# Moving the second-bias residual add and the GELU low-half split from VectorE to GpSimd

A Trainium2 kernel in raw Bass, reviewed for correctness before it was run.

## The reference

~~~python
import numpy as np
import jax
import jax.numpy as jnp
def _softmax(x, axis=-1):
    return jax.nn.softmax(x, axis=axis)
def _gelu(x):
    return jax.nn.gelu(x, approximate=True)
def _silu(x):
    return jax.nn.silu(x)
def _sigmoid(x):
    return jax.nn.sigmoid(x)
def _layernorm(x, axis=-1, eps=1e-05):
    m = jnp.mean(x, axis=axis, keepdims=True)
    v = jnp.var(x, axis=axis, keepdims=True)
    return (x - m) / jnp.sqrt(v + eps)
def _scatter_add(tgt, idx, src, axis=0):
    return tgt.at[idx].add(src)
def _segment_sum(src, seg, n):
    return jax.ops.segment_sum(src, seg, n)
kernel_name = 'mk_seq_preln_d1_jaxref_r4_f8d974'
def setup_inputs(seed: int=0):
    np.random.seed(seed)
    _w = jnp.asarray
    def _L0_attn_setup():
        import jax, jax.numpy as jnp
        import numpy as np
        D_MODEL = 256
        N_HEADS = 16
        HEAD_DIM = 64
        RANK = 8
        RIDGE_EPS = 0.0001
        SCALE = 0.125
        POWER_K = 2
        CHUNK = 128
        DECAY_ALPHA = 0.9
        LN_EPS = 1e-05
        def _layernorm(x, g, b):
            mu = jnp.mean(x, axis=-1, keepdims=True)
            var = jnp.mean(jnp.square(x - mu), axis=-1, keepdims=True)
            return (x - mu) * jax.lax.rsqrt(var + LN_EPS) * g + b
        def _ska_per_lane(q, k, v):
            Dh = q.shape[-1]
            I = jnp.eye(Dh, dtype=q.dtype)
            U0 = I[:, :RANK]
            def step(S, qkv):
                Qc, Kc, Vc = qkv
                G = Kc.T @ Kc + RIDGE_EPS * I
                W = jnp.linalg.solve(G, Kc.T @ Vc)
                U = U0
                for _ in range(POWER_K):
                    U, _ = jnp.linalg.qr(W @ U)
                Wr = U @ (U.T @ W)
                S_new = DECAY_ALPHA * S + Wr
                out = SCALE * (Qc @ S_new)
                return (S_new, out)
            S0 = jnp.zeros((Dh, Dh), dtype=q.dtype)
            _, outs = jax.lax.scan(step, S0, (q, k, v))
            return outs
        def _ska_block(x, ln_g, ln_b, Wq, Wk, Wv, Wo):
            B, S, _ = x.shape
            N = S // CHUNK
            xn = _layernorm(x, ln_g, ln_b)
            def to_lanes(W):
                h = xn @ W
                h = h.reshape(B, S, N_HEADS, HEAD_DIM)
                h = jnp.transpose(h, (0, 2, 1, 3))
                return h.reshape(B * N_HEADS, N, CHUNK, HEAD_DIM)
            q, k, v = (to_lanes(Wq), to_lanes(Wk), to_lanes(Wv))
            o = jax.vmap(_ska_per_lane)(q, k, v)
            o = o.reshape(B, N_HEADS, S, HEAD_DIM)
            o = jnp.transpose(o, (0, 2, 1, 3)).reshape(B, S, N_HEADS * HEAD_DIM)
            return x + o @ Wo
        key = jax.random.key(seed)
        ks = jax.random.split(key, 5)
        B, S = (2, 1024)
        x = jax.random.normal(ks[0], (B, S, D_MODEL), dtype=jnp.float32)
        w_std = 0.02
        Wq = jax.random.normal(ks[1], (D_MODEL, N_HEADS * HEAD_DIM), dtype=jnp.float32) * w_std
        Wk = jax.random.normal(ks[2], (D_MODEL, N_HEADS * HEAD_DIM), dtype=jnp.float32) * w_std
        Wv = jax.random.normal(ks[3], (D_MODEL, N_HEADS * HEAD_DIM), dtype=jnp.float32) * w_std
        Wo = jax.random.normal(ks[4], (N_HEADS * HEAD_DIM, D_MODEL), dtype=jnp.float32) * w_std
        ln_g = jnp.ones((D_MODEL,), dtype=jnp.float32)
        ln_b = jnp.zeros((D_MODEL,), dtype=jnp.float32)
        return {'x': x, 'ln_g': ln_g, 'ln_b': ln_b, 'Wq': Wq, 'Wk': Wk, 'Wv': Wv, 'Wo': Wo}
    _L0_attn_in = _L0_attn_setup()
    def _L0_ffn_setup():
        import jax, jax.numpy as jnp
        import numpy as np
        def _binarize(w):
            alpha = jax.lax.stop_gradient(jnp.mean(jnp.abs(w), axis=1, keepdims=True))
            bw = alpha * jnp.sign(w)
            return w + jax.lax.stop_gradient(bw - w)
        key = jax.random.key(seed)
        k1, k2, k3, k4, k5 = jax.random.split(key, 5)
        D, H = (256, 1024)
        x = jax.random.normal(k1, (64, 196, D), dtype=jnp.float32)
        w1 = jax.random.normal(k2, (H, D), dtype=jnp.float32) * 0.02
        b1 = jax.random.normal(k3, (H,), dtype=jnp.float32) * 0.02
        w2 = jax.random.normal(k4, (D, H), dtype=jnp.float32) * 0.02
        b2 = jax.random.normal(k5, (D,), dtype=jnp.float32) * 0.02
        return {'x': x, 'w1': w1, 'b1': b1, 'w2': w2, 'b2': b2}
    _L0_ffn_in = _L0_ffn_setup()
    _d = {'L0_attn_x': _L0_attn_in['x'], 'L0_attn_ln_g': _L0_attn_in['ln_g'], 'L0_attn_ln_b': _L0_attn_in['ln_b'], 'L0_attn_Wq': _L0_attn_in['Wq'], 'L0_attn_Wk': _L0_attn_in['Wk'], 'L0_attn_Wv': _L0_attn_in['Wv'], 'L0_attn_Wo': _L0_attn_in['Wo'], 'L0_ffn_w1': _L0_ffn_in['w1'], 'L0_ffn_b1': _L0_ffn_in['b1'], 'L0_ffn_w2': _L0_ffn_in['w2'], 'L0_ffn_b2': _L0_ffn_in['b2']}
    _x0 = _d['L0_attn_x']
    _d['L0_attn_x'] = jax.random.normal(jax.random.fold_in(jax.random.key(seed), 1), (4, 1024, 256), dtype=_x0.dtype)
    del _x0
    return _d
def reference(L0_attn_x, L0_attn_ln_g, L0_attn_ln_b, L0_attn_Wq, L0_attn_Wk, L0_attn_Wv, L0_attn_Wo, L0_ffn_w1, L0_ffn_b1, L0_ffn_w2, L0_ffn_b2):
    def _L0_attn_ref(x, ln_g, ln_b, Wq, Wk, Wv, Wo):
        import jax, jax.numpy as jnp
        import numpy as np
        D_MODEL = 256
        N_HEADS = 16
        HEAD_DIM = 64
        RANK = 8
        RIDGE_EPS = 0.0001
        SCALE = 0.125
        POWER_K = 2
        CHUNK = 128
        DECAY_ALPHA = 0.9
        LN_EPS = 1e-05
        def _layernorm(x, g, b):
            mu = jnp.mean(x, axis=-1, keepdims=True)
            var = jnp.mean(jnp.square(x - mu), axis=-1, keepdims=True)
            return (x - mu) * jax.lax.rsqrt(var + LN_EPS) * g + b
        def _ska_per_lane(q, k, v):
            Dh = q.shape[-1]
            I = jnp.eye(Dh, dtype=q.dtype)
            U0 = I[:, :RANK]
            def step(S, qkv):
                Qc, Kc, Vc = qkv
                G = Kc.T @ Kc + RIDGE_EPS * I
                W = jnp.linalg.solve(G, Kc.T @ Vc)
                U = U0
                for _ in range(POWER_K):
                    U, _ = jnp.linalg.qr(W @ U)
                Wr = U @ (U.T @ W)
                S_new = DECAY_ALPHA * S + Wr
                out = SCALE * (Qc @ S_new)
                return (S_new, out)
            S0 = jnp.zeros((Dh, Dh), dtype=q.dtype)
            _, outs = jax.lax.scan(step, S0, (q, k, v))
            return outs
        def _ska_block(x, ln_g, ln_b, Wq, Wk, Wv, Wo):
            B, S, _ = x.shape
            N = S // CHUNK
            xn = _layernorm(x, ln_g, ln_b)
            def to_lanes(W):
                h = xn @ W
                h = h.reshape(B, S, N_HEADS, HEAD_DIM)
                h = jnp.transpose(h, (0, 2, 1, 3))
                return h.reshape(B * N_HEADS, N, CHUNK, HEAD_DIM)
            q, k, v = (to_lanes(Wq), to_lanes(Wk), to_lanes(Wv))
            o = jax.vmap(_ska_per_lane)(q, k, v)
            o = o.reshape(B, N_HEADS, S, HEAD_DIM)
            o = jnp.transpose(o, (0, 2, 1, 3)).reshape(B, S, N_HEADS * HEAD_DIM)
            return x + o @ Wo
        return _ska_block(x, ln_g, ln_b, Wq, Wk, Wv, Wo)
    def _L0_ffn_ref(x, w1, b1, w2, b2):
        import jax, jax.numpy as jnp
        import numpy as np
        def _binarize(w):
            alpha = jax.lax.stop_gradient(jnp.mean(jnp.abs(w), axis=1, keepdims=True))
            bw = alpha * jnp.sign(w)
            return w + jax.lax.stop_gradient(bw - w)
        bw1 = _binarize(w1)
        h = jnp.einsum('bsd,hd->bsh', x, bw1) + b1
        h = jax.nn.gelu(h, approximate=False)
        bw2 = _binarize(w2)
        out = jnp.einsum('bsh,dh->bsd', h, bw2) + b2
        return out
    x = L0_attn_x
    x = x + _L0_attn_ref(_layernorm(x, axis=-1), L0_attn_ln_g, L0_attn_ln_b, L0_attn_Wq, L0_attn_Wk, L0_attn_Wv, L0_attn_Wo)
    x = x + _L0_ffn_ref(_layernorm(x, axis=-1), L0_ffn_w1, L0_ffn_b1, L0_ffn_w2, L0_ffn_b2)
    return x
_drawn_inputs = setup_inputs
def setup_inputs(seed=0):
    import zlib
    import numpy as np
    out = dict(_drawn_inputs(seed))
    spreads = {'L0_attn_ln_g': (1.0, 0.6), 'L0_attn_ln_b': (0.0, 0.8)}
    factors = {'L0_attn_Wq': 3.131,
     'L0_attn_Wk': 3.151,
     'L0_attn_Wv': 3.149,
     'L0_attn_Wo': 3.145,
     'L0_ffn_b1': 21.832,
     'L0_ffn_b2': 5.819}
    for name, (base, spread) in spreads.items():
        noise = np.random.default_rng([zlib.crc32(name.encode()), seed]).standard_normal(out[name].shape)
        drawn = base * np.exp(spread * noise) if base else spread * noise
        out[name] = jnp.asarray(drawn.astype(out[name].dtype))
    for name, factor in factors.items():
        out[name] = (out[name] * factor).astype(out[name].dtype)
    return out
~~~

## The kernel before

This version passed the check below.

Parts that the change does not touch are left out, as marked.

~~~python
from contextlib import ExitStack
import concourse.bass as bass
from concourse import mybir
P = 128
ALU = mybir.AluOpType
ACT = mybir.ActivationFunctionType
AX = mybir.AxisListType
F32 = mybir.dt.float32
F16 = mybir.dt.float16
BATCH, SEQ, DM = 4, 1024, 256
HEADS, HD, RANK = 16, 64, 8
CHUNK = P
CPB = SEQ // CHUNK
NCH = BATCH * CPB
PAIRS = HEADS // 2
QUADS = 4
KT = DM // P
HALF = HD // 2
FF = 1024
FT = FF // P
BANK = 512
NBANKS = 8
RIDGE, LN_EPS, SCALE, DECAY = 1e-4, 1e-5, 0.125, 0.9
GROUPS = (1, 3) + (4,) * 7
FIRST = tuple(sum(GROUPS[:g]) for g in range(len(GROUPS)))
TURNS = tuple(range(NCH))
BANKS = dict(T=1, K=2, V=2, Q=2, G=2, FT=2, FB=1, SP=1, SX=1, SV=1, S=1, U=2, W=2, Y=2, YT=1, Z=2,
             NZ=1, WRA=2, WRB=2, OT=2, WO=1, Y3=1, HID=2, OUT=1)
PE_WEIGHT = dict(T=.25, K=3.45, V=3.45, Q=3.6, G=1.8, FT=.9, FB=.4, SP=.6, SX=.7, SV=.9, S=.5, U=.5, W=1.1, Y=.4, YT=.4,
                 Z=.4, NZ=.4, WRA=.4, WRB=.4, OT=1., WO=3.5, Y3=.3, HID=1.9, OUT=1.9)
ACT_WEIGHT = dict(T=.9, K=1.2, V=1.2, Q=1.2, G=1.2, FT=1.2, FB=.5, SP=.5, SX=1.8, SV=.6, S=.3, U=1.3, W=1.2, Y=.5, YT=.3,
                  Z=.6, NZ=.4, OT=1.2, Y3=.7, GE0=2.5, GE1=2.5)
DVE_WEIGHT = dict(WRA=.5, WRB=.5, WO=1.9, X3=1.3, LO0=.75, LO1=.75, OUT=.95)
SIDE_EVERY = 1.7
FFN_PIECES = 11
def pivot_weight(t):
    return .6 + .0021 * HALF * (HALF - 1 - t)
def plan():
    order, where, before = [], {}, {}
    held = [None] * NBANKS
    taken = [0] * NBANKS
    free = [0.0] * NBANKS
    now = dict(pe=22.0, act=22.0, dve=100.0)
    open_at = dict()
    staged, sweep_order, pivots = [], [], {}
    waiting = [(0, b) for b in range(BATCH)]
    small_at, spread_at, small_done = {}, {}, {}
    gram_at, schur_at, solve_at = {}, {}, {}
    def advance_dve():
        while True:
            for b, t in list(small_at.items()):
                if t <= now["pe"]:
                    del small_at[b]
                    order.append(("SML", b))
                    order.append(("MSTORE", b))
                    now["dve"] = max(now["dve"], t) + 8.0
                    spread_at[b] = now["dve"] + 3.0
            for b, t in list(spread_at.items()):
                if t <= now["pe"]:
                    del spread_at[b]
                    order.append(("MI", b))
                    small_done[b] = now["pe"] + 4.0
            ripe = [s for s in waiting if (gram_at, open_at)[s[0]].get(s[1], 1e9) <= now["pe"]]
            if ripe and len(staged) < 2:
                s = max(ripe, key=lambda s: (s[0], -s[1]))
                waiting.remove(s)
                sweep_order.append(s)
                j = len(sweep_order) - 1
                order.append(("SLOAD", j))
                staged.append((j, now["pe"] + 6.0))
                pivots[j] = 0
            if not staged:
# ... lines 73 to 90 left out
    def put(step, c):
        order.append((step, c))
        if step in BANKS:
# ... lines 94 to 100 left out
            if step in ACT_WEIGHT:
                now["act"] = max(now["act"], now["pe"] + .2) + ACT_WEIGHT[step]
                end = now["act"] + .2
            elif step == "HID":
                end = 1e9
            else:
# ... lines 107 to 117 left out
    SCHUR = ("SP", "SX", "SV")
# ... lines 119 to 134 left out
    SOLVE = ("S", "U", "W", "Y", "YT", "Z")
# ... lines 136 to 231 left out
ORDER, SWEEPS, WHERE, BEFORE = plan()
def build(nc, x, ln_g, ln_b, Wq, Wk, Wv, Wo, w1, b1, w2, b2, out):
    x_chunks = x.rearrange("b s d -> (b s) d").rearrange("(c p) d -> p c d", p=P)
    out_chunks = out.rearrange("b s d -> (b s) d").rearrange("(c p) d -> c p d", p=P)
    def scratch(name, shape):
        return nc.dram_tensor(name, shape, F32, kind="Internal").ap()
# ... lines 238 to 245 left out
    with ExitStack() as ctx:
        def sb(name, shape, dt=F32):
            return ctx.enter_context(nc.sbuf_tensor(name, shape, dt))
        def sem(name):
            return ctx.enter_context(nc.semaphore(name))
        psum = ctx.enter_context(nc.psum_tensor("psum", [P, NBANKS * BANK], F32))
# ... lines 252 to 362 left out
        block = ctx.enter_context(nc.Block())
        def wait(eng, s, value):
            if value > 0:
                eng.wait_ge(s, value)
        def is_filled(step, c):
            k, n = WHERE[step, c]
            return filled[k], n + 1
        def is_drained(step, c):
            k, n = WHERE[step, c]
            return drained[k], n + 1
# ... lines 373 to 389 left out
        J = {s: j for j, s in enumerate(SWEEPS)}
        SWEEP_DMAS = (1, 4)
        PIV = 3
        PER_SWEEP = 1 + PIV * (HALF - 1) + 1
        @block.sync
        def _(sp):
# ... lines 396 to 409 left out
            sp.dma_start(b1c[:], b1.rearrange("(t p) -> p t", p=P), allow_slow_non_contiguous=True).then_inc(b1_loaded, 16)
            sp.dma_start(b2r[:], b2.rearrange("(a d) -> a d", a=1).broadcast_to([P, DM])).then_inc(b2_loaded, 16)
            def load_schur(c):
                b, n = c // CPB, c % 4
# ... lines 414 to 448 left out
            def load_factors(r):
                c = TURNS[r]
                wait(sp, f_stored[c % 2], 16 * (c // 2 + 1))
                if r >= 3:
                    sp.wait_ge(*is_filled("WRB", r - 3))
                sp.dma_start(fl[:, r % 3], f_d[c]).then_inc(fac_loaded[r % 3], 16)
            def load_residual(r):
# ... lines 456 to 458 left out
                if r >= 2:
                    sp.wait_ge(*is_drained("WO", r - 2))
                sp.dma_start(resl[:, r % 2], res_d[TURNS[r]]).then_inc(res_loaded[r % 2], 16)
            for step, c in ORDER:
                if step == "G":
                    sp.wait_ge(*is_drained("G", c))
                    sp.dma_start(gc_d[c].rearrange("h r n -> r h n"), gc[:, c % 2]).then_inc(gc_stored[c % 2], 16)
                elif step == "LC":
                    load_schur(c)
                elif step == "SX":
                    sp.wait_ge(*is_drained("SX", c))
                    sp.dma_start(r_d[c], pt[:, c % 2]).then_inc(r_stored[c % 2], 16)
                elif step == "SV":
                    sp.wait_ge(*is_drained("SV", c))
                    sp.dma_start(sv_d[c], sv[:, c % 2]).then_inc(sv_stored[c % 2], 16)
                elif step == "LS":
                    load_solve(c)
                elif step == "Z":
                    sp.wait_ge(*is_drained("Z", c))
                    sp.dma_start(f_d[c], fac[:, c % 2]).then_inc(f_stored[c % 2], 16)
                elif step == "LF":
# ... lines 480 to 487 left out
                elif step == "OUT":
                    sp.wait_ge(o_done, c + 1)
                    sp.dma_start(out_chunks[TURNS[c]], yo[:, c % 2]).then_inc(out_stored[c % 2], 16)
            for n in range(2):
                sp.wait_ge(out_stored[n], 16 * NCH // 2)
        @block.gpsimd
        def _(pool):
            def load_x(g):
                pool.dma_start(xg[:, g % 2, 0:GROUPS[g]], x_chunks[:, FIRST[g]:FIRST[g] + GROUPS[g]]
                               ).then_inc(x_loaded[g % 2], 16)
            load_x(0)
            load_x(1)
            nc.gpsimd.memset(half_neg[:], -0.5).then_inc(consts_ready, 1)
            nc.gpsimd.memset(ident[:], 0.0).then_inc(eye_ready, 1)
            pool.wait_ge(eye_ready, 1)
            nc.gpsimd.affine_select(out=ident[:], in_=ident[:], compare_op=ALU.not_equal, fill=1.0, base=0,
                                    pattern=[[-1, P]], channel_multiplier=1).then_inc(eye_ready, 1)
            pool.wait_ge(consts_ready, 1)
            for g, size in enumerate(GROUPS):
                pool.wait_ge(veps_ready, 2 * g + 1)
                nc.gpsimd.tensor_tensor(rstd[:, 0:size], veps[:, 0:size], half_neg[:, 0:size], ALU.pow).then_inc(rstd_ready, 1)
                pool.wait_ge(veps_ready, 2 * g + 2)
                nc.gpsimd.tensor_tensor(rstd2[:, 0:size], veps2[:, 0:size], half_neg[:, 0:size], ALU.pow
                                        ).then_inc(rstd_ready, 1)
                pool.wait_ge(res_ready, g + 1)
                if g + 2 < len(GROUPS):
                    load_x(g + 2)
                pool.dma_start(res_d[FIRST[g]:FIRST[g] + size].rearrange("k p d -> p k d"), lng[:, g % 2, 0:size]
                               ).then_inc(res_stored[g % 2], 16)
                if g == 2:
                    nc.gpsimd.memset(ones[:], 1.0).then_inc(consts_ready, 1)
                if g == 3:
                    nc.gpsimd.memset(rr[:], 0.0).then_inc(cleared, 1)
                if g == 4:
                    nc.gpsimd.memset(lt[:], 0.0).then_inc(cleared, 1)
            def load_sweep(j):
                which, b = SWEEPS[j]
                if j >= 2:
                    pool.wait_ge(sweep_stored[j - 2], 16)
                else:
                    for n in range(2):
                        pool.wait_ge(res_stored[n], 16 * len(GROUPS[n::2]))
                buf = work[:, j % 2]
                nc.gpsimd.memset(buf[:, :, HALF:HD], 0.0).then_inc(work_cleared, 1)
                pool.wait_ge(work_cleared, 2 * j + 1)
                eye = sweep_mem[:, HALF * HD * (j % 2) + HALF:HALF * HD * (j % 2 + 1):HD + 1]
                nc.gpsimd.memset(eye, 1.0).then_inc(work_cleared, 1)
                if which == 0:
                    for n in range(2):
                        pool.wait_ge(gc_stored[n], 16 * CPB // 2 * (b + 1))
                    src = gc_d[CPB * b:CPB * (b + 1), :, :, 0:HALF].rearrange("c h (s r) n -> (c h s) r n", s=2)[:, 0:HALF]
                    pool.dma_start(buf[:, :, 0:HALF], src).then_inc(sweep_loaded[j], 16)
                else:
                    for n in range(2):
                        pool.wait_ge(sv_stored[n], 16 * CPB // 2 * (b + 1))
                    for s in range(PAIRS // 2):
                        src = sv_d[CPB * b:CPB * (b + 1), :, s, 0:HALF].rearrange("c (q i) n -> (c q) i n", q=QUADS)
                        pool.dma_start(buf[rows(s), :, 0:HALF], src).then_inc(sweep_loaded[j], 16)
            def store_sweep(j):
                which, b = SWEEPS[j]
                pool.wait_ge(inverted, j + 1)
                pool.dma_start((lead_d, comp_d)[which][b], work[:, j % 2]).then_inc(sweep_stored[j], 16)
            def load_small(b):
                if b:
                    pool.wait_ge(m_inverted, b)
                nc.gpsimd.memset(msw[:, :, RANK:], 0.0).then_inc(m_cleared, 1)
                pool.wait_ge(m_cleared, 2 * b + 1)
                flat = msw[:].rearrange("p i n -> p (i n)")
                nc.gpsimd.memset(flat[:, RANK::2 * RANK + 1], 1.0).then_inc(m_cleared, 1)
                for n in range(2):
                    pool.wait_ge(f_stored[n], 16 * CPB // 2 * (b + 1))
                src = f_d[CPB * b:CPB * (b + 1)].rearrange("c (q r) n -> (c q) r n", q=QUADS)
                for k in range(4):
                    cols = slice((HD + RANK) * k + HD, (HD + RANK) * (k + 1))
                    pool.dma_start(msw[rows(k), :, 0:RANK], src[:, 0:RANK, cols]).then_inc(m_loaded, 16)
            def store_small(b):
                pool.wait_ge(m_inverted, b + 1)
                pool.dma_start(minv_d[b], minv[:]).then_inc(minv_stored, 16)
            for step, c in ORDER:
                if step == "SLOAD":
                    load_sweep(c)
                elif step == "SSTORE":
                    store_sweep(c)
                elif step == "MLOAD":
                    load_small(c)
                elif step == "MSTORE":
                    store_small(c)
                elif step == "WO":
                    pool.wait_ge(ve3_ready, c + 1)
                    nc.gpsimd.tensor_tensor(rs3[:], ve3[:], half_neg[:, 0:1], ALU.pow).then_inc(rs3_ready, 1)
        @block.scalar
        def _(act):
            def place_eyes():
                act.wait_ge(eye_ready, 2)
                act.wait_ge(cleared, 2)
                for a in range(2):
                    sl = rows(2 * a + 1)
                    eye = ident[sl, sl].unsqueeze(1).broadcast_to([HALF, 2 * PAIRS, HALF])
                    nc.scalar.copy(rr[sl, :, :, HALF:].rearrange("p a h n -> p (a h) n"), eye).then_inc(eyes_placed, 1)
                    nc.scalar.copy(lt[sl].rearrange("p a h n -> p (a h) n"), eye).then_inc(eyes_placed, 1)
            def weights(n):
                if n == 0:
                    act.wait_ge(ffw_loaded, 32)
                if n < 4:
                    for t in range(2 * n, 2 * n + 2):
                        wait(act, abs_done, t)
                        nc.scalar.activation(absw[:, 0:DM], w1n[:, t], ACT.Abs, accum_out=alpha1[:, t:t + 1]).then_inc(abs_done, 1)
                elif n < 6:
                    t = n - 4
                    act.wait_ge(abs_done, FT + t)
                    nc.scalar.activation(absw, w2n[:, t], ACT.Abs, accum_out=alpha2[:, t:t + 1]
                                         ).then_inc(abs_done, 1)
                elif n < 10:
                    act.wait_ge(abs_done, FT + KT)
                    t = n - 6
                    part = w1n[:, 4 * t:4 * t + 4] if t < 2 else w2n[:, t - 2]
                    nc.scalar.activation(part, part, ACT.Sign).then_inc(sign_done, 1)
                else:
                    nc.scalar.mul(alpha1[:], alpha1[:], 1.0 / DM).then_inc(alpha_done, 1)
                    nc.scalar.mul(alpha2[:], alpha2[:], 1.0 / FF).then_inc(alpha_done, 1)
                    act.wait_ge(alpha_done, 2)
                    for t in range(KT):
                        nc.scalar.activation(diag[:, t], ident[:], ACT.Copy, scale=alpha2[:, t:t + 1]).then_inc(diag_done, 1)
                    nc.scalar.copy(ident16[:], ident[:]).then_inc(eye16_done, 1)
            def normalized(c):
                if c == 0:
                    act.wait_ge(consts_loaded, 32)
                act.wait_ge(*is_filled("T", c))
                for t in range(KT):
                    ins = nc.scalar.activation(xnt[:, c, t], place("T", c)[:, P * t:P * (t + 1)], ACT.Identity,
# ... lines 618 to 629 left out
            def gram(c):
                act.wait_ge(*is_filled("G", c))
                wait(act, gc_stored[c % 2], 16 * (c // 2))
                nc.scalar.copy(gc[:, c % 2].rearrange("p h n -> p (h n)"), place("G", c)).then_inc(drain("G", c), 1)
            def signs(n):
                act.wait_ge(*is_filled("FT", n))
                if n < 2:
                    dst = s1t[:, n]
                else:
                    dst = s2t[:, 4 * (n - 2):4 * (n - 1)].rearrange("p t d -> p (t d)")
                nc.scalar.copy(dst, place("FT", n)).then_inc(drain("FT", n), 1)
            def leading_inverse(c):
                act.wait_ge(*is_filled("SP", c))
                wait(act, r_stored[c % 2], 16 * (c // 2))
                nc.scalar.copy(pt[:, c % 2].rearrange("p h n -> p (h n)"), place("SP", c)[:, 0:PAIRS * HALF]
                               ).then_inc(drain("SP", c), 1)
# ... lines 646 to 655 left out
            def complements(c):
                act.wait_ge(*is_filled("SV", c))
                wait(act, sv_stored[c % 2], 16 * (c // 2))
                nc.scalar.copy(sv[:, c % 2].rearrange("p s n -> p (s n)"), place("SV", c)[:, 0:12 * HALF]
                               ).then_inc(drain("SV", c), 1)
# ... lines 661 to 680 left out
            def basis_rows(c):
                act.wait_ge(*is_filled("Y", c))
                wait(act, f_stored[c % 2], 16 * (c // 2))
                src = place("Y", c).rearrange("p (b n) -> p b n", b=2)[:, :, 0:2 * HD].rearrange("p b (n e) -> p n b e", e=HD)
                nc.scalar.copy(y2t(fac[:, c % 2]).rearrange("p (n b) e -> p n b e", b=2), src).then_inc(drain("Y", c), 1)
# ... lines 686 to 695 left out
            def applied(r):
                act.wait_ge(*is_filled("NZ", r))
                if r >= 2:
                    act.wait_ge(*is_filled("WRB", r - 2))
                nc.scalar.copy(nz[:, r % 2].rearrange("p k n -> p (k n)"), place("NZ", r)[:, 0:4 * HD]
                               ).then_inc(drain("NZ", r), 1)
            def attended(r):
                act.wait_ge(*is_filled("OT", r))
                if r >= 2:
                    act.wait_ge(*is_filled("WO", r - 2))
                else:
                    act.wait_ge(*is_filled("G", NCH - 1))
                nc.scalar.mul(ot[:, r % 2], place("OT", r), SCALE).then_inc(drain("OT", r), 1)
            def turned(r):
                act.wait_ge(*is_filled("Y3", r))
                if r:
                    act.wait_ge(*is_filled("HID", r - 1))
                nc.scalar.copy(y3t[:].rearrange("p a t r -> p (a t r)"), place("Y3", r)).then_inc(drain("Y3", r), 1)
            def gelu(r, n):
# ... lines 715 to 718 left out
                if n == 0:
                    act.wait_ge(*is_filled("HID", r))
                wait(act, low_done, 2 * (r - 1) + n + 1)
                for t in range(4 * n, 4 * n + 4):
                    nc.scalar.activation(ht[:, P * t:P * (t + 1)], place("HID", r)[:, P * t:P * (t + 1)], ACT.Gelu,
                                         scale=alpha1[:, t:t + 1], bias=b1c[:, t:t + 1]).then_inc(gelu_done, 1)
                if r >= 2:
                    act.wait_ge(*is_filled("OUT", r - 2))
                act.wait_ge(gelu_done, FT * r + 4 * n + 4)
                nc.scalar.copy(hsplit[:, r % 2, 0, 4 * n:4 * n + 4].rearrange("p t r -> p (t r)"),
                               ht[:, BANK * n:BANK * (n + 1)]).then_inc(drain("HID", r) if n else high_done, 1)
            for step, c in ORDER:
                if step == "T":
# ... lines 732 to 777 left out
        def _(dve):
            V = nc.vector
# ... lines 780 to 786 left out
            def statistics(src, size, moments, var_eps):
# ... lines 788 to 792 left out
                settle()
                V.tensor_scalar(var_eps[:, 0:size], moments[:, 0:size, 1], LN_EPS, None, ALU.add).then_inc(veps_ready, 1)
            for g, size in enumerate(GROUPS):
                n = g % 2
# ... lines 797 to 806 left out
                for k in range(size):
                    V.tensor_scalar(xhat[:, FIRST[g] + k], lng[:, n, k], mv2[:, k, 0:1], rstd2[:, k:k + 1],
                                    ALU.subtract, ALU.mult).then_inc(hat_done, 1)
                dve.wait_ge(hat_done, FIRST[g] + size)
                V.tensor_tensor(lng[:, n, 0:size], lng[:, n, 0:size], xg[:, n, 0:size], ALU.add).then_inc(res_ready, 1)
            def pivot(j, t):
                a = work[:, j % 2]
                base = PER_SWEEP * j
                if t == 0:
# ... lines 816 to 818 left out
                    dg = sweep_mem[:, HALF * HD * (j % 2):HALF * HD * (j % 2 + 1):HD + 1]
                    V.tensor_scalar(dg, dg, RIDGE, None, ALU.add).then_inc(swept, 1)
                done = base + 1 + PIV * t
                dve.wait_ge(swept, done)
                V.reciprocal(rd[:, t:t + 1], a[:, t, t:t + 1]).then_inc(swept, 1)
                if t < HALF - 1:
# ... lines 825 to 832 left out
                    rest = a[:, t + 1:HALF, t + 1:t + 1 + HALF]
                    V.tensor_tensor(rest, rest, tile, ALU.subtract).then_inc(swept, 1)
                else:
                    dve.wait_ge(swept, done + 1)
                    V.tensor_tensor(a[:, :, 0:HALF], a[:, :, HALF:HD], rd[:].unsqueeze(2).broadcast_to([P, HALF, HALF]),
                                    ALU.mult).then_inc(inverted, 1)
            def small(b):
# ... lines 840 to 842 left out
                for t in range(RANK - 1):
                    done = base + PIV * t
                    m = RANK - 1 - t
                    tile = mouter[:, 0:m * RANK].rearrange("p (i n) -> p i n", i=m)
                    wait(dve, m_step, done)
                    V.reciprocal(mrd[:, t:t + 1], msw[:, t, t:t + 1]).then_inc(m_step, 1)
                    dve.wait_ge(m_step, done + 1)
                    V.scalar_tensor_tensor(out=tile, in0=msw[:, t, t + 1:RANK].unsqueeze(2).broadcast_to([P, m, RANK]),
                                           scalar=mrd[:, t:t + 1],
                                           in1=msw[:, t, t + 1:t + 1 + RANK].unsqueeze(1).broadcast_to([P, m, RANK]),
                                           op0=ALU.mult, op1=ALU.mult).then_inc(m_step, 1)
                    dve.wait_ge(m_step, done + 2)
                    rest = msw[:, t + 1:RANK, t + 1:t + 1 + RANK]
                    V.tensor_tensor(rest, rest, tile, ALU.subtract).then_inc(m_step, 1)
                done = base + PIV * (RANK - 1)
                dve.wait_ge(m_step, done)
                V.reciprocal(mrd[:, RANK - 1:RANK], msw[:, RANK - 1, RANK - 1:RANK]).then_inc(m_step, 1)
                dve.wait_ge(m_step, done + 1)
                low = msw[:, :, RANK:]
                V.tensor_tensor(msw[:, :, 0:RANK], low, mrd[:].unsqueeze(2).broadcast_to([P, RANK, RANK]), ALU.mult
                                ).then_inc(m_step, 1)
                dve.wait_ge(m_step, done + 2)
                turned = [msw[:, :, RANK * n:RANK * (n + 1)].rearrange("p t i -> p i t") for n in range(2)]
                V.tensor_tensor(mprod[:], turned[1].unsqueeze(2).broadcast_to([P, RANK, RANK, RANK]),
                                turned[0].unsqueeze(1).broadcast_to([P, RANK, RANK, RANK]), ALU.mult).then_inc(m_step, 1)
                dve.wait_ge(m_step, done + 3)
                if b:
                    dve.wait_ge(minv_stored, 16 * b)
                V.tensor_reduce(minv[:], mprod[:], AX.X, ALU.add).then_inc(m_inverted, 1)
            def decay(r, h):
                step = ("WRA", "WRB")[h]
                dve.wait_ge(*is_filled(step, r))
                src = place(step, r).rearrange("p (q n) -> p q n", q=2)[:, :, 0:2 * HD]
                new, old = (state[:, n % 2, BANK // 2 * h:BANK // 2 * (h + 1)].rearrange("p (q n) -> p q n", q=2)
                            for n in (r, r - 1))
                if r >= 2:
                    dve.wait_ge(*is_filled("OT", r - 2))
                if TURNS[r] % CPB == 0:
                    V.tensor_copy(new, src).then_inc(drain(step, r), 1)
                else:
                    dve.wait_ge(*is_drained(step, r - 1))
                    V.scalar_tensor_tensor(out=new, in0=old, scalar=DECAY, in1=src, op0=ALU.mult, op1=ALU.add
                                           ).then_inc(drain(step, r), 1)
            def attention_out(r):
                if r == 0:
                    for m in range(2):
                        dve.wait_ge(gc_stored[m], 16 * NCH // 2)
                    dve.wait_ge(b2_loaded, 16)
                    dve.wait_ge(*is_drained("FB", 0))
                dve.wait_ge(*is_filled("WO", r))
                dve.wait_ge(res_loaded[r % 2], 16 * (r // 2 + 1))
                V.tensor_tensor(x2, place("WO", r)[:, 0:DM], resl[:, r % 2], ALU.add).then_inc(drain("WO", r), 1)
                dve.wait_ge(*is_drained("WO", r))
                V.bn_stats(st3[:], x2).then_inc(ln3_step, 1)
                dve.wait_ge(ln3_step, 4 * r + 1)
                V.bn_aggr(mv3[:], st3[:]).then_inc(ln3_step, 1)
                dve.wait_ge(ln3_step, 4 * r + 2)
                V.tensor_scalar(ve3[:], mv3[:, 1:2], LN_EPS, None, ALU.add).then_inc(ve3_ready, 1)
                V.tensor_tensor(x2b[:, r % 3], x2, b2r[:], ALU.add).then_inc(x2b_done, 1)
            def third_norm(r):
                dve.wait_ge(rs3_ready, r + 1)
                V.tensor_scalar(x3, x2, mv3[:, 0:1], rs3[:], ALU.subtract, ALU.mult).then_inc(ln3_step, 1)
                if r:
                    dve.wait_ge(*is_filled("Y3", r - 1))
                V.tensor_scalar(x3split[:, 0], x2, mv3[:, 0:1], rs3[:], ALU.subtract, ALU.mult).then_inc(ln3_step, 1)
                dve.wait_ge(ln3_step, 4 * r + 4)
                V.tensor_tensor(x3split[:, 1], x3, x3split[:, 0], ALU.subtract).then_inc(x3_ready, 1)
            def low(r, n):
                if n == 0:
                    dve.wait_ge(high_done, r + 1)
                else:
                    dve.wait_ge(*is_drained("HID", r))
                t = slice(4 * n, 4 * n + 4)
                V.tensor_tensor(hsplit[:, r % 2, 1, t].rearrange("p t r -> p (t r)"), ht[:, BANK * n:BANK * (n + 1)],
                                hsplit[:, r % 2, 0, t].rearrange("p t r -> p (t r)"), ALU.subtract).then_inc(low_done, 1)
            def finish(r):
                dve.wait_ge(*is_filled("OUT", r))
                V.tensor_tensor(ysc, place("OUT", r)[:, 0:DM], alpha2r[:], ALU.mult).then_inc(drain("OUT", r), 1)
                dve.wait_ge(*is_drained("OUT", r))
                dve.wait_ge(x2b_done, r + 1)
                wait(dve, out_stored[r % 2], 16 * (r // 2))
                V.tensor_tensor(yo[:, r % 2], ysc, x2b[:, r % 3], ALU.add).then_inc(o_done, 1)
            for step, c in ORDER:
                if step == "PIV":
                    pivot(*c)
                elif step == "SML":
                    small(c)
                elif step == "WRA":
                    decay(c, 0)
                elif step == "WRB":
                    decay(c, 1)
                elif step == "WO":
                    attention_out(c)
                elif step == "X3":
                    third_norm(c)
                elif step == "LO0":
                    low(c, 0)
                elif step == "LO1":
                    low(c, 1)
                elif step == "OUT":
                    finish(c)
        @block.tensor
        def _(pe):
            mm = nc.tensor.matmul
            def begin(step, c):
                for held, e in BEFORE[step, c]:
                    pe.wait_ge(*is_drained(held, e))
                return place(step, c)
            def transpose_input(c):
                if c == 0:
                    pe.wait_ge(eye_ready, 2)
                dst = begin("T", c)
                pe.wait_ge(hat_done, c + 1)
                for t in range(KT):
                    ins = nc.tensor.transpose(dst[:, P * t:P * (t + 1)], xhat[:, c, P * t:P * (t + 1)], ident[:])
                ins.then_inc(fill("T", c), 1)
            def project(step, c, n):
                if c == 0:
                    pe.wait_ge(qkv_loaded[n], 16)
                dst = begin(step, c)
                pe.wait_ge(*is_drained("T", c))
                for half in range(2):
                    cols = slice(BANK * half, BANK * (half + 1))
                    for t in range(KT):
                        ins = mm(dst[:, cols], xnt[:, c, t], wqkv[:, n, t, cols], start=t == 0, stop=t == KT - 1)
                ins.then_inc(fill(step, c), 1)
            def queries(r):
                if r == 0:
                    pe.wait_ge(qkv_loaded[2], 16)
                dst = begin("Q", r)
                for h in range(PAIRS):
                    cols = slice(P * h, P * (h + 1))
                    for t in range(KT):
                        ins = mm(dst[:, cols], wqkv[:, 2, t, cols], xnt[:, TURNS[r], t], start=t == 0, stop=t == KT - 1)
                ins.then_inc(fill("Q", r), 1)
            def gram(c):
                dst = begin("G", c)
                pe.wait_ge(*is_drained("K", c))
                pe.wait_ge(*is_drained("V", c))
                for h in range(PAIRS):
                    for a in range(2):
# ... lines 984 to 986 left out
            def signs(n):
                dst = begin("FT", n)
                pe.wait_ge(sign_done, 4)
                for t in range(8):
                    if n < 2:
                        src = w1n[:, t, P * n:P * (n + 1)]
                    else:
                        h = 4 * (n - 2) + t // 2
                        src = w2n[:, t % 2, P * h:P * (h + 1)]
# ... lines 996 to 1012 left out
            def crosses(c):
                dst = begin("SX", c)
                pe.wait_ge(*is_drained("SP", c))
                for h in range(PAIRS):
                    at = slice(HALF * h, HALF * (h + 1))
# ... lines 1018 to 1024 left out
            def complements(c):
                if c == 0:
                    pe.wait_ge(eyes_placed, 4)
                dst = begin("SV", c)
                pe.wait_ge(*is_drained("SX", c))
                for h in range(PAIRS):
                    at = slice(3 * HALF * (h // 2), 3 * HALF * (h // 2 + 1))
# ... lines 1032 to 1044 left out
            def lower_rows(c):
                dst = begin("U", c)
                pe.wait_ge(*is_drained("S", c))
                for s in range(PAIRS // 2):
                    for q in range(QUADS):
# ... lines 1050 to 1053 left out
            def solved(c):
                dst = begin("W", c)
                pe.wait_ge(*is_drained("U", c))
                for q in range(QUADS):
                    for turned in range(2):
# ... lines 1059 to 1066 left out
            def basis_rows(c):
                dst = begin("Y", c)
                pe.wait_ge(*is_drained("W", c))
                for n in range(2):
                    for q in range(QUADS):
# ... lines 1072 to 1076 left out
            def basis(c):
                dst = begin("YT", c)
                pe.wait_ge(*is_drained("Y", c))
                src = fac[:, c % 2, 4 * (HD + RANK):]
                for n in range(2):
                    ins = nc.tensor.transpose(dst[:, P * n:P * (n + 1)], src[:, P * n:P * (n + 1)], ident[:])
                ins.then_inc(fill("YT", c), 1)
            def factors(c):
                dst = begin("Z", c)
                pe.wait_ge(*is_drained("YT", c))
                for n in range(2):
                    for q in range(QUADS):
# ... lines 1089 to 1105 left out
            def operator(r, half):
                step = ("WRA", "WRB")[half]
                dst = begin(step, r)
                pe.wait_ge(*is_drained("NZ", r))
                for n in range(2):
                    for a in range(2):
# ... lines 1112 to 1118 left out
            def attend(r):
                dst = begin("OT", r)
                pe.wait_ge(*is_drained("Q", r))
                pe.wait_ge(*is_drained("WRA", r))
                pe.wait_ge(*is_drained("WRB", r))
                for q in range(QUADS):
                    for n in range(2):
# ... lines 1126 to 1130 left out
            def project_out(r):
                if r == 0:
                    pe.wait_ge(wo_loaded, 64)
                dst = begin("WO", r)
                pe.wait_ge(*is_drained("OT", r))
                for h in range(PAIRS):
                    at = BANK * (h % 2) + P * (h // 2)
                    ins = mm(dst[:, 0:DM], ot[:, r % 2, at:at + P], wo[:, h], start=h == 0, stop=h == PAIRS - 1)
                ins.then_inc(fill("WO", r), 1)
            def turn(r):
                if r == 0:
# ... lines 1142 to 1149 left out
            def hidden(r):
                if r == 0:
                    for n in range(4):
                        pe.wait_ge(*is_drained("FT", n))
                dst = begin("HID", r)
                pe.wait_ge(*is_drained("Y3", r))
                for t in range(FT):
                    for k in range(KT):
                        for part in range(2):
                            ins = mm(dst[:, P * t:P * (t + 1)], s1t[:, k, P * t:P * (t + 1)], y3t[:, part, k],
                                     start=k + part == 0, stop=k + part == KT)
                ins.then_inc(fill("HID", r), 1)
            def output(r):
                dst = begin("OUT", r)
                for n in range(2):
                    pe.wait_ge(low_done, 2 * r + n + 1)
                    for t in range(4 * n, 4 * n + 4):
                        for part in range(2):
                            ins = mm(dst[:, 0:DM], hsplit[:, r % 2, part, t], s2t[:, t], start=t + part == 0,
                                     stop=t + part == FT)
                ins.then_inc(fill("OUT", r), 1)
            for step, c in ORDER:
                if step == "T":
# ... lines 1173 to 1219 left out
_INS = ["L0_attn_x", "L0_attn_ln_g", "L0_attn_ln_b", "L0_attn_Wq", "L0_attn_Wk", "L0_attn_Wv", "L0_attn_Wo",
        "L0_ffn_w1", "L0_ffn_b1", "L0_ffn_w2", "L0_ffn_b2"]
def kernel(**inputs):
# ... lines 1223 to 1228 left out
    for name in _INS:
        a = _np.ascontiguousarray(inputs[name])
        arrays[f"in_{name}_dram"] = a
        args.append(nc.dram_tensor(f"in_{name}_dram", a.shape, _mybir.dt.from_np(a.dtype), kind="ExternalInput").ap())
    args.append(nc.dram_tensor("out_0_dram", (BATCH, SEQ, DM), _mybir.dt.float32, kind="ExternalOutput").ap())
# ... lines 1234 to 1237 left out
~~~

## The change

VectorE carries the pivots, the third layer norm and the final combine, so the change takes two independent elementwise jobs off it. The `x2 + b2r` add that makes `x2b`, and the subtraction that makes the low half of `hsplit`, now run on GpSimd at the `WO`, `LO0` and `LO1` steps. New waits protect `x2` and `x2b` across the engine boundary. The planner's VectorE weights drop the moved work.

~~~diff
--- before.py
+++ after.py
@@ -29,9 +29,9 @@
 PE_WEIGHT = dict(T=.25, K=3.45, V=3.45, Q=3.6, G=1.8, FT=.9, FB=.4, SP=.6, SX=.7, SV=.9, S=.5, U=.5, W=1.1, Y=.4, YT=.4,
                  Z=.4, NZ=.4, WRA=.4, WRB=.4, OT=1., WO=3.5, Y3=.3, HID=1.9, OUT=1.9)
 ACT_WEIGHT = dict(T=.9, K=1.2, V=1.2, Q=1.2, G=1.2, FT=1.2, FB=.5, SP=.5, SX=1.8, SV=.6, S=.3, U=1.3, W=1.2, Y=.5, YT=.3,
                   Z=.6, NZ=.4, OT=1.2, Y3=.7, GE0=2.5, GE1=2.5)
-DVE_WEIGHT = dict(WRA=.5, WRB=.5, WO=1.9, X3=1.3, LO0=.75, LO1=.75, OUT=.95)
+DVE_WEIGHT = dict(WRA=.5, WRB=.5, WO=1.5, X3=1.3, OUT=.95)
 SIDE_EVERY = 1.7
 FFN_PIECES = 11
 def pivot_weight(t):
     return .6 + .0021 * HALF * (HALF - 1 - t)
@@ -562,8 +562,23 @@
                     pool.dma_start(msw[rows(k), :, 0:RANK], src[:, 0:RANK, cols]).then_inc(m_loaded, 16)
             def store_small(b):
                 pool.wait_ge(m_inverted, b + 1)
                 pool.dma_start(minv_d[b], minv[:]).then_inc(minv_stored, 16)
+            def biased(r):
+                if r == 0:
+                    pool.wait_ge(b2_loaded, 16)
+                pool.wait_ge(*is_drained("WO", r))
+                wait(pool, o_done, r - 2)
+                nc.gpsimd.tensor_tensor(x2b[:, r % 3], x2, b2r[:], ALU.add).then_inc(x2b_done, 1)
+            def low(r, n):
+                if n == 0:
+                    pool.wait_ge(high_done, r + 1)
+                else:
+                    pool.wait_ge(*is_drained("HID", r))
+                t = slice(4 * n, 4 * n + 4)
+                nc.gpsimd.tensor_tensor(hsplit[:, r % 2, 1, t].rearrange("p t r -> p (t r)"), ht[:, BANK * n:BANK * (n + 1)],
+                                        hsplit[:, r % 2, 0, t].rearrange("p t r -> p (t r)"), ALU.subtract
+                                        ).then_inc(low_done, 1)
             for step, c in ORDER:
                 if step == "SLOAD":
                     load_sweep(c)
                 elif step == "SSTORE":
@@ -574,8 +589,13 @@
                     store_small(c)
                 elif step == "WO":
                     pool.wait_ge(ve3_ready, c + 1)
                     nc.gpsimd.tensor_tensor(rs3[:], ve3[:], half_neg[:, 0:1], ALU.pow).then_inc(rs3_ready, 1)
+                    biased(c)
+                elif step == "LO0":
+                    low(c, 0)
+                elif step == "LO1":
+                    low(c, 1)
         @block.scalar
         def _(act):
             def place_eyes():
                 act.wait_ge(eye_ready, 2)
@@ -886,36 +906,27 @@
             def attention_out(r):
                 if r == 0:
                     for m in range(2):
                         dve.wait_ge(gc_stored[m], 16 * NCH // 2)
-                    dve.wait_ge(b2_loaded, 16)
                     dve.wait_ge(*is_drained("FB", 0))
                 dve.wait_ge(*is_filled("WO", r))
                 dve.wait_ge(res_loaded[r % 2], 16 * (r // 2 + 1))
+                wait(dve, x2b_done, r)
                 V.tensor_tensor(x2, place("WO", r)[:, 0:DM], resl[:, r % 2], ALU.add).then_inc(drain("WO", r), 1)
                 dve.wait_ge(*is_drained("WO", r))
                 V.bn_stats(st3[:], x2).then_inc(ln3_step, 1)
                 dve.wait_ge(ln3_step, 4 * r + 1)
                 V.bn_aggr(mv3[:], st3[:]).then_inc(ln3_step, 1)
                 dve.wait_ge(ln3_step, 4 * r + 2)
                 V.tensor_scalar(ve3[:], mv3[:, 1:2], LN_EPS, None, ALU.add).then_inc(ve3_ready, 1)
-                V.tensor_tensor(x2b[:, r % 3], x2, b2r[:], ALU.add).then_inc(x2b_done, 1)
             def third_norm(r):
                 dve.wait_ge(rs3_ready, r + 1)
                 V.tensor_scalar(x3, x2, mv3[:, 0:1], rs3[:], ALU.subtract, ALU.mult).then_inc(ln3_step, 1)
                 if r:
                     dve.wait_ge(*is_filled("Y3", r - 1))
                 V.tensor_scalar(x3split[:, 0], x2, mv3[:, 0:1], rs3[:], ALU.subtract, ALU.mult).then_inc(ln3_step, 1)
                 dve.wait_ge(ln3_step, 4 * r + 4)
                 V.tensor_tensor(x3split[:, 1], x3, x3split[:, 0], ALU.subtract).then_inc(x3_ready, 1)
-            def low(r, n):
-                if n == 0:
-                    dve.wait_ge(high_done, r + 1)
-                else:
-                    dve.wait_ge(*is_drained("HID", r))
-                t = slice(4 * n, 4 * n + 4)
-                V.tensor_tensor(hsplit[:, r % 2, 1, t].rearrange("p t r -> p (t r)"), ht[:, BANK * n:BANK * (n + 1)],
-                                hsplit[:, r % 2, 0, t].rearrange("p t r -> p (t r)"), ALU.subtract).then_inc(low_done, 1)
             def finish(r):
                 dve.wait_ge(*is_filled("OUT", r))
                 V.tensor_tensor(ysc, place("OUT", r)[:, 0:DM], alpha2r[:], ALU.mult).then_inc(drain("OUT", r), 1)
                 dve.wait_ge(*is_drained("OUT", r))
@@ -934,12 +945,8 @@
                 elif step == "WO":
                     attention_out(c)
                 elif step == "X3":
                     third_norm(c)
-                elif step == "LO0":
-                    low(c, 0)
-                elif step == "LO1":
-                    low(c, 1)
                 elif step == "OUT":
                     finish(c)
         @block.tensor
         def _(pe):
~~~

## The check

The check is the build for the chip, then a run in the instruction-level simulator with its race detector on. The run must end, and the outputs must be finite and agree with the reference within bounds. The ways it can end:

A. it passes
B. a data race: two accesses to the same memory (SBUF, PSUM or DRAM) that nothing orders, a PSUM bank conflict among them
C. a semaphore race: a wait that different increments can meet, or an increment or clear that is not ordered with a wait and can change what the wait sees
D. deadlock or hang: instructions wait on each other for ever, whether the build finds the cycle, the simulator stops, or the run times out
E. NaN or inf turns up in an output or on the way
F. wrong values: finite, but they differ from the reference by more than the check allows
G. a read of memory that was never written or still holds another tile's data, or an access out of bounds
H. the build refuses the kernel: no space, an operand or instruction that the hardware rules do not allow, or a check of the builder such as low-precision accumulation
I. the chip stops the program with an error

## The review, before the run

The arithmetic, slices and access patterns are unchanged; only the engine is new. The risk lies in ordering that VectorE's queue used to give for free, and in GpSimd's queue blocking somewhere new.

**`x2`.** VectorE writes it in `attention_out(r)`; GpSimd now reads it in `biased(r)`.
- Read after write: `pool.wait_ge(*is_drained("WO", r))`, and the add that writes `x2` carries that increment.
- Write after read: `wait(dve, x2b_done, r)` precedes the write for trip r. Trips 0 to r-1 give exactly r increments, so `biased(r-1)` has finished. At r = 0 the wait is skipped and there is no earlier reader.

**`x2b`, three slots.** Slot r % 3 was last read by `finish(r-3)`, whose increment brings `o_done` to r-2. `wait(pool, o_done, r - 2)` is exact: r = 3 waits for 1, and r = 0..2 skip. `finish(r)` still waits for `x2b_done` at r+1.

**`b2r`.** The `b2_loaded` wait moved to GpSimd with its only visible reader. VectorE keeps the `gc_stored` and `FB` waits. The `gc_stored` ordering reaches GpSimd through the `WO` drain, which covers a possible overlay of `x2` or `x2b` on the Gram buffer.

**`ht`.** ACT writes it, waits for `gelu_done`, then copies the high half and raises `high_done` (n = 0) or the `HID` drain (n = 1). `low` waits for exactly those. ACT's overwrite in trip r+1 waits for `low_done` at 2r+n+1, which is the increment from `low(r, n)`.

**`hsplit`.** The low half of slot r % 2 was last read by PE in `OUT` of r-2. ACT waits for that fill before the high copy, and GpSimd follows the copy, so the order is transitive. The high half is rewritten at r+2, after ACT has waited for later `low_done` values. PE's waits at 2r+1 and 2r+2 match two increments per trip.

**Semaphores.** `x2b_done` and `low_done` each still have a single incrementing engine. The bank counters behind `is_drained` advance only after the bank's previous drain, so a new GpSimd waiter adds no ambiguity.

**Lost transitive order.** VectorE no longer waits on ACT inside `low`. The visible VectorE work has its own waits: `Y3` for `x3split`, `OUT` for the result, `out_stored` for `yo`, and `OT` for `state`. ACT and PE used `low_done` for `ht` and `hsplit`, not to learn of other VectorE accesses.

**Deadlock.** This deserves the least trust: GpSimd now interleaves `biased` and `low` with sweep and small-matrix DMAs.
- At `WO` r it raises `rs3_ready` before it can block on `o_done`, so `X3` is not held up by the new wait.
- `finish(r-3)` must be reachable without later GpSimd work. The old three-slot rotation already required `OUT` r-3 before `WO` r on VectorE, or it would have overwritten live data.
- VectorE at `WO` r needs GpSimd only through `WO` r-1.
- `X3` already depended on GpSimd's in-order progress, so the sweep loads and stores already sat in that chain.
- - `LO0` and `LO1` need `GE0` and `GE1`, which need earlier `LO` steps, the `HID` fill and the `OUT` fill of r-2. No cycle appears.

**Planner.** Removing `LO0` and `LO1` from `DVE_WEIGHT` shifts `ORDER`, and a hidden direct lookup would fail at build. `put` tests `if step in ACT_WEIGHT`, so a membership test for VectorE is likely. Bank waits come from the plan itself.

**Legality and numerics.** Every moved operand is in SBUF; the Trainium skill's "PSUM — Partial Sum Buffer" page forbids GpSimd any PSUM operand, and none appears here. GpSimd already runs `tensor_tensor`. Both operations are elementwise within a partition, so the lack of order between Q7 cores described in "GPSIMD Engine Reference" does not bite. Rounding into the low half should not change materially. No new uninitialised read appears.

Chances: A 0.85, B 0.04, C 0.01, D 0.04, E 0.005, F 0.02, G 0.005, H 0.025, I 0.005.

Forecast: A

## The result

The version failed with a data race.

~~~text
RaceCondition: Single-core race (core 0)
WRITE(gc) without proper synchronization with prior op READ(gc) which is DVE instruction #1435, but this WRITE is only synchronized with DVE instructions through #1434.
Prior Instruction I-6732 : DVE TensorTensor wait:S[out_stored1]>=224 out=[dt.float32@yo_set+256:[[512, 128], [1, 256]]] in=[dt.float32@gc_set+1536:[[2048, 128], [1, 256]], dt.float32@x2b_set+512:[[768, 128], [1, 256]]] op=AluOpType.add  update:S[o_done]++1
Current Instruction I-6734 : DVE TensorTensor wait:S[filled4]>=129 out=[dt.float32@gc_set+1536:[[2048, 128], [1, 256]]] in=[dt.float32@psum_set+2048:[[4096, 128], [1, 256]], dt.float32@alpha2r_set:[[256, 128], [1, 256]]] op=AluOpType.mult  update:S[drained4]++1
~~~

## The repair

A later version passed the same check. Against the failing version:

~~~diff
--- before.py
+++ after.py
@@ -922,18 +922,19 @@
                 dve.wait_ge(rs3_ready, r + 1)
                 V.tensor_scalar(x3, x2, mv3[:, 0:1], rs3[:], ALU.subtract, ALU.mult).then_inc(ln3_step, 1)
                 if r:
                     dve.wait_ge(*is_filled("Y3", r - 1))
                 V.tensor_scalar(x3split[:, 0], x2, mv3[:, 0:1], rs3[:], ALU.subtract, ALU.mult).then_inc(ln3_step, 1)
                 dve.wait_ge(ln3_step, 4 * r + 4)
                 V.tensor_tensor(x3split[:, 1], x3, x3split[:, 0], ALU.subtract).then_inc(x3_ready, 1)
             def finish(r):
                 dve.wait_ge(*is_filled("OUT", r))
+                wait(dve, o_done, r)
                 V.tensor_tensor(ysc, place("OUT", r)[:, 0:DM], alpha2r[:], ALU.mult).then_inc(drain("OUT", r), 1)
                 dve.wait_ge(*is_drained("OUT", r))
                 dve.wait_ge(x2b_done, r + 1)
                 wait(dve, out_stored[r % 2], 16 * (r // 2))
                 V.tensor_tensor(yo[:, r % 2], ysc, x2b[:, r % 3], ALU.add).then_inc(o_done, 1)
             for step, c in ORDER:
                 if step == "PIV":
                     pivot(*c)
                 elif step == "SML":
~~~

## Why

**The buffer.** `finish(r)` uses `ysc` as a single scratch tile with no trip index. It writes it with `V.tensor_tensor(ysc, place("OUT", r)[:, 0:DM], alpha2r[:], ALU.mult)` and reads it with `V.tensor_tensor(yo[:, r % 2], ysc, x2b[:, r % 3], ALU.add).then_inc(o_done, 1)`. In the message `ysc` shows up as `gc_set+1536`, memory in the `gc` buffer.

**Which trips.** The prior instruction waits for `out_stored1` at 224 = 16 × 14. So r // 2 = 14 with r odd, which gives r = 29. The offsets agree: `yo_set+256` is slot 1 (29 % 2), and `x2b_set+512` is slot 2 (29 % 3). The prior instruction is therefore the final add of `finish(29)`, and the current one is the multiply of the next `finish`, trip 30 if `OUT` runs in order.

**The race.** The multiply overwrites `ysc` while nothing proves that the add has finished reading it. Both run on VectorE, but the checker does not accept queue order as completion. It wants a semaphore that shows instruction #1435 has completed.

The multiply waits only for the `OUT` fill. What is known by then reaches #1434. That fits the multiply of `finish(29)`, which VectorE itself waits for through `is_drained("OUT", r)`. The add comes one instruction later. The `out_stored` wait does not help: it stands after the `ysc` write and covers only trip r - 2.

**What the change removed.** Before it, `low` ran on VectorE and raised `low_done`. PE waits for that in `output(r)` with `pe.wait_ge(low_done, 2 * r + n + 1)` before it raises the `OUT` fill.

If `LO1` of trip r came after `OUT` of r - 1 in VectorE's queue, the fill showed that a later VectorE instruction had completed. The checker's "through #1434" counts VectorE instructions as a prefix, so the earlier add was covered too. Once `low` moved to GpSimd, the same semaphore value no longer comes from VectorE, and what it still implies about VectorE's progress did not reach the add of trip 29.

**Why so late.** In most trips other VectorE work can restore the cover. `attention_out` waits for the `WO` drain that it raises itself, and `third_norm` waits for its own `ln3_step` value. Either one, placed between two `finish` calls, proves the earlier add complete. There are 32 trips and the report falls near the end. The two instructions are two identifiers apart (6732 and 6734), which leaves no room for such a step.

**The repair.** The one added line, `wait(dve, o_done, r)`, stands before the multiply. In the printed code only `finish` raises `o_done`, once per trip, so the value r means that all adds of trips 0 to r - 1 have completed. At trip 30 it demands 30, which includes the add of trip 29. This cures the race for every trip, wherever `ORDER` places the other steps, as long as `OUT` runs in trip order. VectorE waits for an increment of an instruction ahead of it in its own queue, so no cycle arises. The later version passed, and its diff contains nothing else.

**Not settled.** `plan()` is partly left out, and the change to `DVE_WEIGHT` may also have moved steps in `ORDER`. The runs do not show whether the lost `low_done` chain alone opened the race, or whether a shifted order took away another self-wait as well. Keeping the old weights with the new engine assignment is not run.

## On a chip

Nothing shown settles whether this fault does harm on a chip. The Trainium skill's "VectorE: DVE Perf Modes" page reports stale data for a same-engine read after write with no semaphore, but this is a write after read, which it does not measure. The missing semaphore order is real in the code, while corruption on silicon is unproven.

## The review in hindsight

The review never listed `ysc` among its buffers. The step that went wrong is under lost transitive order: "ACT and PE used `low_done` for `ht` and `hsplit`, not to learn of other VectorE accesses." That looked at why the waits were written, not at what they also proved. PE's `low_done` wait fed the `OUT` fill, and `finish` waits for that fill.

The same paragraph accepted "`OUT` for the result" as cover. After the change that wait protects the PSUM operand, not the SBUF tile being overwritten.

Putting `finish(r)` directly in front of `finish(r+1)` would have shown the fault. `ysc` has no index. Its last reader raises `o_done`, and no VectorE wait in the printed code used `o_done`. The `out_stored` wait comes after the write and reaches back two trips. The review asked the right question about lost order and then tested it on the wrong buffers. B received 0.04.

## What to carry to other kernels

When work moves off an engine, list every semaphore it used to raise and follow each waiter back to the old engine. Those loops may have been the only proof that the engine's own earlier instructions had completed. Then check every single-buffered scratch tile that the old engine both writes and reads, with two trips back to back and no other step between them. VectorE's program order does not count as completion for the race detector, so such a tile needs a wait or an explicit drain that proves its last reader has completed; a wait on that reader's own semaphore shows it directly.
